# A change to a kernel

A Trainium2 kernel in Tile. Each change is traced through the code before it is run; then its result is given, and at the end why.

## The inputs

From the reference program:

~~~python
kernel_name = 'mk_perceiver_d1_seqx_r2_7116a6'
~~~

The reference program's inputs, by name, type and shape:

~~~text
x: float32 [1, 512, 512]
ctx_1024: float32 [1, 8192, 512]
L0_xattn_gamma_x: float32 [512]
L0_xattn_beta_x: float32 [512]
L0_xattn_gamma_l: float32 [512]
L0_xattn_beta_l: float32 [512]
L0_xattn_Wq: float32 [512, 512]
L0_xattn_Wkv: float32 [512, 1024]
L0_xattn_Wo: float32 [512, 512]
L0_attn_Wq: float32 [8, 512, 512]
L0_attn_bq: float32 [8, 512]
L0_attn_Wk: float32 [8, 512, 512]
L0_attn_bk: float32 [8, 512]
L0_attn_Wv: float32 [8, 512, 512]
L0_attn_bv: float32 [8, 512]
L0_attn_Wo: float32 [8, 512, 512]
L0_attn_bo: float32 [8, 512]
L0_attn_ln1_s: float32 [8, 512]
L0_attn_ln1_b: float32 [8, 512]
L0_attn_Wf1: float32 [8, 512, 2048]
L0_attn_bf1: float32 [8, 2048]
L0_attn_Wf2: float32 [8, 2048, 512]
L0_attn_bf2: float32 [8, 512]
L0_attn_ln2_s: float32 [8, 512]
L0_attn_ln2_b: float32 [8, 512]
L0_ffn_controller: float32 [512, 16, 4]
L0_ffn_f1: float32 [512, 16, 4, 64]
L0_ffn_f2: float32 [16, 4, 64, 512]
L0_ffn_bias: float32 [16, 4, 64]
~~~

## The kernel

This version passes the check below.

~~~python
from contextlib import ExitStack
import concourse.bass as bass
import concourse.tile as tile
from concourse import mybir
from concourse._compat import with_exitstack
from concourse.masks import make_identity
F32 = mybir.dt.float32
I32 = mybir.dt.int32
AF = mybir.ActivationFunctionType
ALU = mybir.AluOpType
AX = mybir.AxisListType
PSUM = bass.MemoryType.PSUM
DRAM = bass.MemoryType.DRAM
P = 128
D = 512
DC = D // P
T = 512
TT = T // P
CTX = 8192
BLK = 512
NBLK = CTX // BLK
SPT = 4
NT = NBLK // SPT
NCHUNK = (CTX + T) // P
HD = 64
NPAIR = 4
NL = 8
DFF = 2048
NF = DFF // P
GS = 16
NG = T // GS
NES = 64
SCALE = HD**-0.5
C_GX, C_BX, C_GL, C_BL = 0, 4, 8, 12
C_BQ, C_BK, C_BV = 16, 48, 80
C_BF1 = 112
C_EB = C_BF1 + NL * NF
NCOL = C_EB + NES // 2
R_BO, R_S1, R_B1, R_BF2, R_S2, R_B2 = range(6)
K_ROT, K_MASK, K_GM, K_TIE, K_PICK = 0, 128, 640, 648, 664
NSQ = NES * (P // GS) // P
NC = 664
NK = NC + NSQ * P
@with_exitstack
def perceiver_kernel(
    ctx: ExitStack, tc: tile.TileContext, x, cx, wq_x, wkv_x, wo_x, wq, wk, wv, wo, wf1, wf2,
    ctrl, f1, f2, cols, rows, consts, trig, out,
):
    nc = tc.nc
    def pool(name, bufs, space=None, stack=ctx):
        kw = {} if space is None else {"space": space}
        return stack.enter_context(tc.tile_pool(name=name, bufs=bufs, **kw))
    cpool = pool("const", 1)
    res = pool("res", 1)
    small = pool("small", 4)
    BIGW = DC * 512
    def big_tile(p, name):
        return p.tile([P, BIGW], F32, tag="big", name=name)
    ident = cpool.tile([P, P], F32, name="ident")
    make_identity(nc, ident)
    x_sb = res.tile([P, TT, D], F32, name="x_sb")
    col = cpool.tile([P, NCOL], F32, name="col")
    nc.sync.dma_start(out=col, in_=cols)
    cst = cpool.tile([P, NC], F32, name="cst")
    nc.sync.dma_start(out=cst, in_=consts[:, :NC])
    def rsqrt_of(var, n, eps):
        ve = small.tile([P, n], F32, tag=f"ve{n}", name="ve")
        nc.vector.tensor_scalar(ve, var, eps, None, ALU.add)
        yi = small.tile([P, n], I32, tag=f"yi{n}", name="yi")
        nc.vector.tensor_scalar(yi, ve.bitcast(I32), 1, None, ALU.logical_shift_right)
        vh = small.tile([P, n], F32, tag=f"vh{n}", name="vh")
        nc.vector.tensor_scalar(vh, ve, -0.5, None, ALU.mult)
        yg = small.tile([P, n], I32, tag=f"yg{n}", name="yg")
        nc.vector.tensor_scalar(yg, yi, -1.0, float(0x5F3759DF), ALU.mult, ALU.add)
        y = yg.bitcast(F32)
        for _ in range(3):
            t = small.tile([P, n], F32, tag=f"nt{n}", name="nt")
            if n == 1:
                nc.vector.scalar_tensor_tensor(t, y, y, vh, ALU.mult, ALU.mult)
            else:
                nc.vector.tensor_tensor(t, y, y, ALU.mult)
                nc.vector.tensor_tensor(t, t, vh, ALU.mult)
            y2 = small.tile([P, n], F32, tag=f"ny{n}", name="ny")
            nc.vector.scalar_tensor_tensor(y2, t, 1.5, y, ALU.add, ALU.mult)
            y = y2
        return y
    def moments(src, n):
        mv = small.tile([P, n, 2], F32, tag=f"mv{n}", name="mv")
        for i in range(n):
            st = small.tile([P, 6], F32, tag="st", name="st")
            nc.vector.bn_stats(st, src[:, i, :])
            nc.vector.bn_aggr(mv[:, i, :], st)
        return mv
    def normalize(dst, src, n, eps):
        mv = moments(src, n)
        r = rsqrt_of(mv[:, :, 1], n, eps)
        for i in range(n):
            nc.vector.tensor_scalar(
                dst[:, i, :], src[:, i, :], mv[:, i, 0:1], r[:, i : i + 1], ALU.subtract, ALU.mult
            )
    def weights(p, src, name):
        w = big_tile(p, name)[:, : DC * 512].rearrange("p (c f) -> p c f", c=DC)
        nc.sync.dma_start(out=w, in_=src.rearrange("(c p) f -> p c f", p=P))
        return w
    xa = ExitStack()
    xpool = pool("xattn", 1, stack=xa)
    cbp = pool("x_rows", 4, stack=xa)
    xnp = pool("x_feat", 4, stack=xa)
    kvp = pool("x_kv", 24, stack=xa)
    sp = pool("x_s", 17, stack=xa)
    tmp = pool("x_tmp", 1, stack=xa)
    ps_s = pool("ps_s", 3, PSUM, stack=xa)
    ps_j = pool("ps_j", 2, PSUM, stack=xa)
    ps_m = pool("ps_m", 1, PSUM, stack=xa)
    ps_o = pool("ps_o", 1, PSUM, stack=xa)
    xa.enter_context(tc.manual_schedule(engines={nc.tensor.engine}))
    def rows_tile(name):
        return cbp.tile([P, D], F32, tag="rows", name=name)
    def kv_tile(name):
        return kvp.tile([P, BLK], F32, tag="kv", name=name)
    def bank(name, shape=None):
        return ps_j.tile(shape or [P, BLK], F32, tag="j", name=name)
    def load_rows(tiles, src):
        for t, dst in enumerate(tiles):
            nc.sync.dma_start(out=dst, in_=src[t * P : (t + 1) * P, :])
    mvs, roots = {}, {}
    def moments_of(b, t):
        if t == 0:
            mvs[b] = small.tile([P, TT, 2], F32, tag="mvx", name="mvx")
        st = small.tile([P, 6], F32, tag="st", name="st")
        nc.vector.bn_stats(st, rows_of[b][t])
        nc.vector.bn_aggr(mvs[b][:, t, :], st)
    def roots_of(b):
        roots[b] = rsqrt_of(mvs[b][:, :, 1], TT, 1e-5)
    def centre(b, t):
        src = rows_of[b][t]
        nc.vector.tensor_scalar(
            src, src, mvs[b][:, t, 0:1], roots[b][:, t : t + 1], ALU.subtract, ALU.mult
        )
    def normalizing(b):
        yield from ((moments_of, b, t) for t in range(TT))
        yield (roots_of, b)
        yield from ((centre, b, t) for t in range(TT))
    lat = [rows_tile(f"lat{t}") for t in range(TT)]
    load_rows(lat, x)
    wqx = [kv_tile(f"wqx{c}") for c in range(DC)]
    load_rows(wqx, wq_x)
    wkv = xpool.tile([P, DC, 2 * D], F32, tag="wkv", name="wkv")
    nc.sync.dma_start(out=wkv, in_=wkv_x.rearrange("(c p) f -> p c f", p=P))
    ones = cpool.tile([P, HD], F32, name="ones")
    nc.gpsimd.memset(ones, 1.0)
    qT = xpool.tile([P, NPAIR, T], F32, tag="qT", name="qT")
    oT = [xpool.tile([P, 2, T], F32, tag=f"oT{p}", name=f"oT{p}") for p in range(2)]
    oT += [x_sb[:, 2 * i : 2 * i + 2, :] for i in range(2)]
    H2 = HD // 2
    k_sb, v_sb, xT, part, rows_of, trigs = {}, {}, {}, {}, {}, {}
    def transpose_rows(b, dc, gcol, bcol):
        tiles = rows_of[b]
        pt = bank("pt")
        for t in range(TT):
            nc.tensor.transpose(pt[:, t * P : (t + 1) * P], tiles[t][:, dc * P : (dc + 1) * P], ident)
        xT[b, dc] = xnp.tile([P, BLK], F32, tag="xn", name="xn")
        nc.scalar.activation(
            xT[b, dc], pt, AF.Identity,
            bias=col[:, bcol + dc : bcol + dc + 1], scale=col[:, gcol + dc : gcol + dc + 1],
        )
    def keys_of(b, j):
        pk = bank("pk")
        for dc in range(DC):
            nc.tensor.matmul(
                pk, wkv[:, dc, j * P : (j + 1) * P], xT[b, dc], start=(dc == 0), stop=(dc == DC - 1)
            )
        half = j % 2
        if half == 0:
            for c in ("cos0", "sin0", "sin1", "cos1"):
                part[c] = tmp.tile([P, BLK], F32, tag=c, name=c)
        if b == 0:
            nc.scalar.copy(part["cos" + str(half)], pk)
        else:
            for i, c in enumerate(("cos", "sin")):
                nc.vector.tensor_tensor(part[c + str(half)], pk, trigs[b][:, i, :], ALU.mult)
        if half == 0:
            return
        lo, hi = part["cos0"], part["cos1"]
        if b:
            nc.gpsimd.tensor_tensor(lo, lo, part["sin1"], ALU.subtract)
            nc.gpsimd.tensor_tensor(hi, hi, part["sin0"], ALU.add)
        for p in (j - 1, j):
            k_sb[b, p] = kv_tile(f"k{b}_{p}")
            for h in range(2):
                src = slice((p % 2 * 2 + h) * H2, (p % 2 * 2 + h + 1) * H2)
                for i, half_of in enumerate((lo, hi)):
                    o = h * HD + i * H2
                    nc.sync.dma_start(out=k_sb[b, p][o : o + H2, :], in_=half_of[src, :])
    def values_of(b, t):
        pv = bank("pv")
        for dc in range(DC):
            nc.tensor.matmul(
                pv, xT[b, dc][:, t * P : (t + 1) * P], wkv[:, dc, D:], start=(dc == 0), stop=(dc == DC - 1)
            )
        for p in range(NPAIR):
            if t == 0:
                v_sb[b, p] = kv_tile(f"v{b}_{p}")
            nc.scalar.copy(v_sb[b, p][:, t * P : (t + 1) * P], pv[:, p * P : (p + 1) * P])
    wo_last, x_last = [], []
    def fetch_block(b):
        rows_of[b] = [rows_tile(f"cb{t}") for t in range(TT)]
        load_rows(rows_of[b], cx[(b - 1) * BLK : b * BLK, :])
        trigs[b] = xpool.tile([P, 2, BLK], F32, tag="trig", name="tg", bufs=1)
        nc.sync.dma_start(out=trigs[b], in_=trig[:, b - 1])
    def normalize_block(b):
        for f, *a in normalizing(b):
            f(*a)
    def fetch_last():
        wo_last.extend(rows_tile(f"wo{p}") for p in range(NPAIR))
        load_rows(wo_last, wo_x)
    rows_of[0] = lat
    normalize_block(0)
    normalize_block(0)
    for dc in range(DC):
        transpose_rows(0, dc, C_GL, C_BL)
    fetch_block(1)
    for p in range(NPAIR):
        pk = bank("pq")
        for dc in range(DC):
            nc.tensor.matmul(
                pk, wqx[dc][:, p * P : (p + 1) * P], xT[0, dc], start=(dc == 0), stop=(dc == DC - 1)
            )
        nc.vector.tensor_scalar(qT[:, p, :], pk, SCALE, None, ALU.mult)
    for j in range(DC):
        keys_of(0, j)
        values_of(0, j)
    normalize_block(1)
    STEP = 3
    units, met, k = [], [0] * NPAIR, 0
    while min(met) < NCHUNK:
        p = k % NPAIR
        upto = min(NCHUNK, int(5 + STEP * k)) if k else 4
        if upto > met[p]:
            units.append((p, met[p], upto))
            met[p] = upto
        k += 1
    size = [c1 - c0 for p, c0, c1 in units]
    last_of = {p: max(u for u in range(len(units)) if units[u][0] == p) for p in range(NPAIR)}
    steps = [(u, i) for u, n in enumerate(size) for i in range(n)]
    end = [sum(size[: u + 1]) - 1 for u in range(len(units))]
    todo = {}
    def at(s, f, *a):
        todo.setdefault(s, []).append((f, a))
    need = {}
    for s, (u, i) in enumerate(steps):
        need.setdefault((units[u][1] + i) // TT, s)
    begin = 0
    for b in range(1, NBLK + 1):
        work = [(0.55, transpose_rows, b, dc, C_GX, C_BX) for dc in range(DC)]
        work.append((0.0, fetch_block, b + 1) if b < NBLK else (0.0, fetch_last))
        ahead = list(normalizing(b + 1)) if b < NBLK else []
        for f, j in zip((keys_of, keys_of, values_of, keys_of, keys_of, values_of, values_of, values_of),
                        (0, 1, 0, 2, 3, 1, 2, 3)):
            work.append((3.47, f, b, j))
            if len(work) > 7:
                work += [(0.0, *ahead.pop(0)) for _ in range(min(2, len(ahead)))]
        stop = max(begin + 1, need[b] - 1)
        total, done = sum(c[0] for c in work), 0.0
        for c, f, *a in work:
            at(begin + min(int(done / total * (stop - begin)), stop - begin - 1), f, *a)
            done += c
        begin = stop
    scores, mx, mrow, alpha, mbc, es, po = {}, {}, {}, {}, {}, {}, {}
    def score(u, i):
        p, c0, c1 = units[u]
        b, o = divmod((c0 + i) * P, BLK)
        pc = [ps_s.tile([P, T], F32, tag="s", name="pc") for h in range(2)]
        for h in range(2):
            hs = slice(h * HD, (h + 1) * HD)
            nc.tensor.matmul(pc[h], k_sb[b, p][hs, o : o + P], qT[hs, p, :], start=True, stop=True)
        sc = scores[u, i] = sp.tile([P, 2, T], F32, tag="s", name="sc")
        for h in range(2):
            nc.scalar.copy(sc[:, h, :], pc[h])
            if i == 1:
                if h == 0:
                    mx[u] = xpool.tile([P, 2, T], F32, tag="mx", name="mx")
                nc.vector.tensor_tensor(mx[u][:, h, :], pc[h], scores[u, 0][:, h, :], ALU.max)
            elif i:
                nc.vector.tensor_tensor(mx[u][:, h, :], pc[h], mx[u][:, h, :], ALU.max)
    def maxima(u):
        p = units[u][0]
        new = small.tile([P, 2 * TT], F32, tag="mrow", name="mrow", bufs=8)
        for h in range(2):
            pt = bank("pmx", [P, TT, P])
            for qc in range(TT):
                nc.tensor.transpose(pt[:, qc, :], mx[u][:, h, qc * P : (qc + 1) * P], ident)
            nc.vector.tensor_reduce(new[:, h * TT : (h + 1) * TT], pt, AX.X, ALU.max)
        if p in mrow:
            nc.vector.tensor_tensor(new, new, mrow[p], ALU.max)
            a = alpha[u] = small.tile([P, 2 * TT], F32, tag="alpha", name="alpha", bufs=4)
            nc.vector.tensor_tensor(a, mrow[p], new, ALU.subtract)
            nc.scalar.activation(a, a, AF.Exp)
        mrow[p] = new
    def maxima_rows(u):
        mbc[u] = ps_m.tile([P, 2, T], F32, tag="m", name="mbc")
        m = mrow[units[u][0]]
        for c in range(2 * TT):
            h, qc = divmod(c, TT)
            nc.tensor.transpose(
                mbc[u][:, h, qc * P : (qc + 1) * P], m[:, c : c + 1].to_broadcast([P, P]), ident
            )
    def shrink(u):
        p = units[u][0]
        pa = bank("pa")
        for qc in range(TT):
            for h in range(2):
                c = h * TT + qc
                nc.tensor.matmul(
                    pa[h * HD : (h + 1) * HD, qc * P : (qc + 1) * P],
                    alpha[u][:, c : c + 1].to_broadcast([P, HD]), ident,
                    start=True, stop=True,
                )
        nc.vector.tensor_tensor(
            oT[p], oT[p], pa.unsqueeze(1).to_broadcast([P, 2, T]), ALU.mult
        )
    def exponentials(u, i):
        sc = scores[u, i]
        nc.vector.tensor_tensor(sc, sc, mbc[u], ALU.subtract)
        nc.scalar.activation(sc, sc, AF.Exp)
        if i == 1:
            es[u] = xpool.tile([P, 2, T], F32, tag="es", name="es")
            nc.gpsimd.tensor_tensor(es[u], scores[u, 0], sc, ALU.add)
        elif i:
            nc.gpsimd.tensor_tensor(es[u], es[u], sc, ALU.add)
    def weigh(u, i):
        p, c0, c1 = units[u]
        b, t = divmod(c0 + i, TT)
        if i == 0:
            if u in alpha:
                shrink(u)
            po[u] = ps_o.tile([P, T], F32, tag="o", name="po")
        for h in range(2):
            nc.tensor.matmul(
                po[u][h * HD : (h + 1) * HD, :],
                v_sb[b, p][:, t * P + h * HD : t * P + (h + 1) * HD],
                scores[u, i][:, h, :], start=(i == 0), stop=(i == c1 - c0 - 1),
            )
        if i == c1 - c0 - 1:
            gather(oT[p][:, 0, :], po[u], u)
    outT = {}
    def gather(dst, src, u):
        if u in alpha:
            nc.vector.tensor_tensor(dst, src, dst, ALU.add)
        else:
            nc.scalar.copy(dst, src)
    def sums(u):
        p = units[u][0]
        pd = bank("pd")
        for h in range(2):
            nc.tensor.matmul(pd[h * HD : (h + 1) * HD, :], ones, es[u][:, h, :], start=True, stop=True)
        gather(oT[p][:, 1, :], pd, u)
        if u == last_of[p]:
            outT[p] = kv_tile(f"out{p}")
            nc.vector.reciprocal(oT[p][:, 1, :], oT[p][:, 1, :])
            nc.vector.tensor_tensor(outT[p], oT[p][:, 0, :], oT[p][:, 1, :], ALU.mult)
    for u, n in enumerate(size):
        at(end[u], maxima, u)
        span = size[u + 1] if u + 1 < len(size) else n
        for i in range(n):
            s = end[u] + 2 + i * span // n
            at(s, exponentials, u, i)
            at(s + 2, weigh, u, i)
        at(end[u] + 1 + span + 2, sums, u)
    rank = {exponentials: 3, maxima: 2, maxima_rows: 4, weigh: 5, sums: 6}
    for u in range(len(size)):
        at(end[u] + 1, maxima_rows, u)
    for s in range(max(todo) + 1):
        if s < len(steps):
            score(*steps[s])
        for f, a in sorted(todo.get(s, []), key=lambda e: rank.get(e[0], 1)):
            f(*a)
    x_last.extend(xnp.tile([P, D], F32, tag="xn", name="xl") for t in range(TT))
    load_rows(x_last, x)
    for t in range(TT):
        pc = bank("pc")
        for p in range(NPAIR):
            nc.tensor.matmul(
                pc, outT[p][:, t * P : (t + 1) * P], wo_last[p], start=(p == 0), stop=(p == NPAIR - 1)
            )
        nc.vector.tensor_tensor(x_sb[:, t, :], pc, x_last[t], ALU.add)
    xa.close()
    big = pool("big", 2 * NT)
    fc_ = pool("f_c", 1)
    w_c = fc_.tile([P, DC, NES], F32, name="w_c")
    nc.sync.dma_start(out=w_c, in_=ctrl.rearrange("(c p) e -> p c e", p=P))
    pick = fc_.tile([NES, NSQ, P], F32, name="pick")
    nc.sync.dma_start(
        out=pick, in_=consts[:NES, K_PICK : K_PICK + NSQ * P].rearrange("s (q r) -> s q r", q=NSQ)
    )
    def transpose_into(dst, src, t, space, tag):
        pt = space.tile([P, DC, P], F32, tag=tag, name="pt")
        for dc in range(DC):
            nc.tensor.transpose(pt[:, dc, :], src[:, dc * P : (dc + 1) * P], ident)
        nc.scalar.copy(dst[:, :, t * P : (t + 1) * P], pt)
    with ExitStack() as s_:
        mm = pool("ps_mm", 5, PSUM, stack=s_)
        acc = pool("ps_acc", 3, PSUM, stack=s_)
        cpl = pool("s_cur", 2, stack=s_)
        rpool = pool("s_rows", 1, stack=s_)
        qkv = pool("s_qkv", 2, stack=s_)
        fea = pool("s_fea", 4, stack=s_)
        hpool = pool("s_h", NF, stack=s_)
        H = T // 2
        EARLY = 5
        ncol = rpool.tile([P, C_BV - C_BQ], F32, name="ncol")
        nc.vector.tensor_scalar(ncol, col[:, C_BQ:C_BV], -1.0, None, ALU.mult)
        def elu1(ps, c, e, accum=None):
            m = qkv.tile([P, T], F32, name="m")
            nc.scalar.activation(m, ps, AF.Relu, bias=ncol[:, c - C_BQ : c - C_BQ + 1], scale=-1.0)
            r = qkv.tile([P, T], F32, name="r")
            nc.scalar.activation(r, ps, AF.Relu, bias=col[:, c : c + 1])
            nc.scalar.activation(m, m, AF.Exp, scale=-1.0)
            nc.vector.scalar_tensor_tensor(m, m, -1.0, r, ALU.add, ALU.add)
            if accum is None:
                nc.gpsimd.tensor_scalar(e, m, 1.0, None, ALU.add)
            else:
                nc.vector.tensor_scalar(e, m, 1.0, None, ALU.add, ALU.add, accum_out=accum)
        def feature(ps, w, c0, xT, t0=0, n=T):
            for dc in range(DC):
                nc.tensor.matmul(
                    ps[:, t0 : t0 + n], w[:, dc, c0 : c0 + P], xT[:, dc, t0 : t0 + n],
                    start=(dc == 0), stop=(dc == DC - 1),
                )
        def features(chunks, xT, late, done):
            held = [(mm.tile([P, T], F32, tag="mm", name="ps"), *c) for c in chunks[:EARLY]]
            for t0 in (0, H):
                for i, (ps, w, c0) in enumerate(held):
                    feature(ps, w, c0, xT, t0, H)
                    if t0:
                        done(i, ps)
                if not t0:
                    for t, src in late:
                        transpose_into(xT, src, t, acc, "acc")
            for i, (w, c0) in enumerate(chunks[EARLY:], EARLY):
                ps = mm.tile([P, T], F32, tag="mm", name="ps")
                feature(ps, w, c0, xT)
                done(i, ps)
        def residual(ps, old, bias, mv, i, t):
            g = qkv.tile([P, D], F32, tag="g", name="g", bufs=4)
            nc.vector.tensor_tensor(g, ps, bias, ALU.add)
            nc.scalar.activation(g, g, AF.Gelu_apprx_tanh)
            nc.vector.tensor_tensor(g, g, old[:, t, :], ALU.add)
            st = small.tile([P, 6], F32, tag="st", name="st")
            nc.vector.bn_stats(st, g)
            nc.vector.bn_aggr(mv[:, i, :], st)
            return g
        def norm(g, mv, r, i, new, scale, shift, t):
            nc.vector.scalar_tensor_tensor(g, g, mv[:, i, 0:1], scale, ALU.subtract, ALU.mult)
            nc.vector.scalar_tensor_tensor(new[:, t, :], g, r[:, i : i + 1], shift, ALU.mult, ALU.add)
        cur = cpl.tile([P, TT, D], F32, tag="cur", name="cur0")
        curT = cpl.tile([P, DC, T], F32, tag="curT", name="curT0")
        normalize(cur, x_sb, TT, 1e-5)
        late = []
        for t in range(TT):
            transpose_into(curT, cur[:, t, :], t, acc, "acc")
        s_.enter_context(tc.manual_schedule(engines={nc.tensor.engine}))
        for l in range(NL):
            w_k = weights(big, wk[l], f"wk{l}")
            w_q = weights(big, wq[l], f"wq{l}")
            w_v = weights(big, wv[l], f"wv{l}")
            w_o = weights(big, wo[l], f"wo{l}")
            w_1 = [weights(big, wf1[l][:, i * 512 : (i + 1) * 512], f"w1_{l}_{i}") for i in range(4)]
            w_2 = [weights(big, wf2[l][i * 512 : (i + 1) * 512, :], f"w2_{l}_{i}") for i in range(4)]
            row = []
            for i in range(6):
                rt = rpool.tile([P, D], F32, tag="row", name=f"row{l}_{i}", bufs=9)
                nc.scalar.dma_start(out=rt, in_=rows[l, i].partition_broadcast(P))
                row.append(rt)
            kf, ksum, y, vt = {}, {}, {}, {}
            def taken(i, ps):
                ac = i % DC
                if i < DC:
                    kf[ac] = fea.tile([P, T], F32, tag="k", name="kf")
                    ksum[ac] = small.tile([P, 1], F32, tag="ksum", name="ksum")
                    elu1(ps, C_BK + l * DC + ac, kf[ac], ksum[ac])
                elif i < 2 * DC:
                    qf = fea.tile([P, T], F32, tag="q", name="qf", bufs=2)
                    elu1(ps, C_BQ + l * DC + ac, qf)
                    y[ac] = fea.tile([P, T], F32, tag="y", name="y")
                    nc.vector.tensor_scalar(y[ac], qf, ksum[ac], 1e-6, ALU.mult, ALU.add)
                    nc.vector.reciprocal(y[ac], y[ac])
                    nc.gpsimd.tensor_tensor(y[ac], qf, y[ac], ALU.mult)
                else:
                    c = C_BV + l * DC + ac
                    kvs = small.tile([P, 1], F32, tag="kvs", name="kvs")
                    nc.vector.scalar_tensor_tensor(
                        kf[ac], ps, col[:, c : c + 1], kf[ac], ALU.add, ALU.mult, accum_out=kvs
                    )
                    nc.vector.tensor_scalar(y[ac], y[ac], kvs, None, ALU.mult)
                    vt[ac] = y[ac]
            chunks = [(w, ac * P) for w in (w_k, w_q, w_v) for ac in range(DC)]
            features(chunks, curT, late, taken)
            mid = cpl.tile([P, TT, D], F32, tag="cur", name="mid")
            midT = cpl.tile([P, DC, T], F32, tag="curT", name="midT")
            for t0 in (0, 2):
                po = [acc.tile([P, D], F32, tag="acc", name=f"po_{l}_{t0 + i}") for i in range(2)]
                cuts = (0, DC - 1, DC) if t0 == 0 else (0, DC)
                for a0, a1 in zip(cuts, cuts[1:]):
                    for i in range(2):
                        ts = slice((t0 + i) * P, (t0 + i + 1) * P)
                        for ac in range(a0, a1):
                            nc.tensor.matmul(
                                po[i], vt[ac][:, ts], w_o[:, ac, :], start=(ac == 0), stop=(ac == DC - 1)
                            )
                mv = small.tile([P, 2, 2], F32, tag="mv2", name="mv")
                g = [residual(po[i], cur, row[R_BO], mv, i, t0 + i) for i in range(2)]
                r = rsqrt_of(mv[:, :, 1], 2, 1e-6)
                for i in range(2):
                    norm(g[i], mv, r, i, mid, row[R_S1], row[R_B1], t0 + i)
            for t in range(2):
                transpose_into(midT, mid[:, t, :], t, acc, "acc")
            late = [(t, mid[:, t, :]) for t in (2, 3)]
            hT = {}
            def hidden(fc, ps):
                hT[fc] = hpool.tile([P, T], F32, tag="h", name="h")
                c = C_BF1 + l * NF + fc
                nc.scalar.activation(hT[fc], ps, AF.Gelu_apprx_tanh, bias=col[:, c : c + 1])
            features([(w_1[fc // 4], (fc % 4) * P) for fc in range(NF)], midT, late, hidden)
            cur = cpl.tile([P, TT, D], F32, tag="cur", name="cur")
            curT = cpl.tile([P, DC, T], F32, tag="curT", name="curT") if l + 1 < NL else None
            for t in range(TT):
                pf = acc.tile([P, D], F32, tag="acc", name="pf")
                for fc in range(NF):
                    nc.tensor.matmul(
                        pf, hT[fc][:, t * P : (t + 1) * P], w_2[fc // 4][:, fc % 4, :],
                        start=(fc == 0), stop=(fc == NF - 1),
                    )
                mv = small.tile([P, 1, 2], F32, tag="mv1", name="mv")
                g = residual(pf, mid, row[R_BF2], mv, 0, t)
                norm(g, mv, rsqrt_of(mv[:, :, 1], 1, 1e-6), 0, cur, row[R_S2], row[R_B2], t)
                if l + 1 < NL and t and t < 3:
                    transpose_into(curT, cur[:, t - 1, :], t - 1, acc, "acc")
            late = [(t, cur[:, t, :]) for t in (2, 3)]
        for t in range(TT):
            nc.vector.tensor_tensor(x_sb[:, t, :], x_sb[:, t, :], cur[:, t, :], ALU.add)
    with ExitStack() as f_:
        mm = pool("ps_mmf", 4, PSUM, stack=f_)
        acc = pool("ps_accf", 4, PSUM, stack=f_)
        fp = pool("f", 1, stack=f_)
        ft = pool("f_t", 3, stack=f_)
        fb = pool("f_b", 10, stack=f_)
        w_f1 = [weights(big, f1[:, i * 512 : (i + 1) * 512], f"f1_{i}") for i in range(8)]
        z = big_tile(fb, "z").rearrange("p (t d) -> p t d", t=TT)
        zT = big_tile(fb, "zT").rearrange("p (c t) -> p c t", c=DC)
        perm = fp.tile([NES, T], F32, name="perm")
        selT = [big_tile(fb, f"selT{dc}").rearrange("p (e g) -> p e g", e=NES) for dc in range(DC)]
        w_f2 = [weights(fb if i < 4 else big, f2[i * 512 : (i + 1) * 512, :], f"f2_{i}") for i in range(8)]
        GT = P // GS
        for t in range(TT):
            ts = slice(t * P, (t + 1) * P)
            normalize(z[:, t : t + 1], x_sb[:, t : t + 1], 1, 1e-5)
            transpose_into(zT, z[:, t, :], t, mm, "mm")
            pl = mm.tile([NES, P], F32, tag="mm", name="pl")
            for dc in range(DC):
                nc.tensor.matmul(pl, w_c[:, dc, :], zT[:, dc, ts], start=(dc == 0), stop=(dc == DC - 1))
            lg = ft.tile([NES, GT, GS], F32, name="lg")
            nc.vector.tensor_tensor(
                lg, pl.rearrange("p (g s) -> p g s", s=GS),
                cst[:NES, K_TIE : K_TIE + GS].unsqueeze(1).to_broadcast([NES, GT, GS]), ALU.add,
            )
            gm = ft.tile([NES, GT], F32, name="gm")
            nc.vector.tensor_reduce(gm, lg, AX.X, ALU.max)
            nc.vector.tensor_tensor(
                perm[:, ts].rearrange("p (g s) -> p g s", s=GS), lg,
                gm.unsqueeze(2).to_broadcast([NES, GT, GS]), ALU.is_equal,
            )
            pp = mm.tile([P, NES], F32, tag="mm", name="pp")
            nc.tensor.transpose(pp, perm[:, ts], ident[:NES, :NES])
            bd = ft.tile([P, NES, GT], F32, name="bd")
            nc.vector.tensor_tensor(
                bd, pp.unsqueeze(2).to_broadcast([P, NES, GT]),
                cst[:, K_GM : K_GM + GT].unsqueeze(1).to_broadcast([P, NES, GT]), ALU.mult,
            )
            for dc in range(DC):
                psl = mm.tile([P, NES, GT], F32, tag="mm", name="psl")
                nc.tensor.matmul(
                    psl.rearrange("p e g -> p (e g)"), z[:, t, dc * P : (dc + 1) * P],
                    bd.rearrange("p e g -> p (e g)"), start=True, stop=True,
                )
                eng = nc.scalar.copy if dc % 2 else nc.vector.tensor_copy
                eng(selT[dc].rearrange("p e (g t) -> p e g t", t=TT)[:, :, :, t], psl)
        px = []
        for q in range(NSQ):
            pe = mm.tile([P, T], F32, tag="mm", name="pe")
            nc.tensor.matmul(pe, pick[:, q, :], perm, start=True, stop=True)
            px.append(fp.tile([P, T], F32, name=f"px{q}"))
            nc.vector.tensor_tensor(px[q], pe, cst[:, K_MASK : K_MASK + T], ALU.mult)
        NPR = NES // 2
        PB = 512 // NG
        inn = fp.tile([P, NPR, NG], F32, name="inn")
        it2 = [big_tile(fb, f"it2_{q}").rearrange("p (t d) -> p t d", t=TT) for q in range(NSQ)]
        for bk in range(NPR // PB):
            pi = mm.tile([P, PB, NG], F32, tag="mm", name="pi")
            for k in range(PB):
                for e in range(2):
                    es = 2 * (bk * PB + k) + e
                    for dc in range(DC):
                        nc.tensor.matmul(
                            pi[e * HD : (e + 1) * HD, k, :],
                            w_f1[es // 8][:, dc, (es % 8) * HD : (es % 8 + 1) * HD],
                            selT[dc][:, es, :], start=(dc == 0), stop=(dc == DC - 1),
                        )
            dst = inn[:, bk * PB : (bk + 1) * PB, :]
            bcol = col[:, C_EB + bk * PB : C_EB + (bk + 1) * PB]
            nc.vector.tensor_tensor(dst, pi, bcol.unsqueeze(2).to_broadcast([P, PB, NG]), ALU.add)
            nc.vector.tensor_scalar(dst, dst, 0.0, None, ALU.max)
        for o in range(NES // 8):
            pis = [mm.tile([P, D], F32, tag="mm", name=f"pis{e}") for e in range(2)]
            for k in range(4):
                for e in range(2):
                    hs = slice(e * HD, (e + 1) * HD)
                    nc.tensor.matmul(
                        pis[e][k * NG : (k + 1) * NG, :], inn[hs, 4 * o + k, :], w_f2[o][hs, k, :],
                        start=True, stop=True,
                    )
            for e in range(2):
                it = ft.tile([P, D], F32, name="it", bufs=6)
                (nc.scalar.copy if e else nc.vector.tensor_copy)(it, pis[e])
                j = 2 * (o % 2) + e
                for t in range(TT):
                    (nc.sync if e else nc.gpsimd).dma_start(
                        out=it2[o // 2][j * NG : (j + 1) * NG, t, :],
                        in_=it.rearrange("(r t) d -> t r d", t=TT)[t],
                    )
        po = [acc.tile([P, D], F32, tag="acc", name=f"po_f{t}") for t in range(TT)]
        for q in range(NSQ):
            for t in range(TT):
                nc.tensor.matmul(
                    po[t], px[q][:, t * P : (t + 1) * P], it2[q][:, t, :], start=(q == 0), stop=(q == NSQ - 1)
                )
        for t in range(TT):
            y = ft.tile([P, D], F32, name="y")
            nc.vector.tensor_tensor(y, po[t], x_sb[:, t, :], ALU.add)
            nc.sync.dma_start(out=out[t * P : (t + 1) * P, :], in_=y)
def _constants():
    import numpy as np
    f = np.float32
    c = np.zeros((P, NK), f)
    for m in range(P):
        lo = m % HD < HD // 2
        c[m + HD // 2 if lo else m - HD // 2, K_ROT + m] = -1.0 if lo else 1.0
    rows = np.arange(P)
    c[:, K_MASK : K_MASK + T] = np.arange(T)[None, :] // GS % (P // GS) == rows[:, None] % (P // GS)
    c[:, K_GM : K_GM + P // GS] = np.arange(P // GS)[None, :] == rows[:, None] // GS
    c[:, K_TIE : K_TIE + GS] = np.linspace(0.0, 1e-6, GS).astype(f)
    j, k = rows // NG, rows % NG // (P // GS)
    for q in range(NSQ):
        c[8 * (2 * q + j // 2) + j % 2 + 2 * k, K_PICK + q * P + rows] = 1.0
    inv = (f(1.0) / np.power(f(10000.0), np.arange(0, HD, 2, dtype=f) / f(HD))).astype(f)
    theta = np.arange(CTX, dtype=f)[None, :] * inv[rows % (HD // 2)][:, None]
    trig = np.stack([np.cos(theta), np.sin(theta)], 1).astype(f)
    trig = trig.reshape(P, 2, NBLK, BLK).transpose(0, 2, 1, 3)
    return c, np.ascontiguousarray(trig)
def kernel(**inputs):
    import numpy as np
    import concourse.bacc as bacc
    from concourse.bass_utils import run_bass_kernel_spmd
    a = {k: np.asarray(v) for k, v in inputs.items()}
    xa, at, ff = ({k[len(s):]: v for k, v in a.items() if k.startswith(s)} for s in ("L0_xattn_", "L0_attn_", "L0_ffn_"))
    def by_feature(v):
        return v.reshape(-1, P).T
    cols = np.concatenate(
        [by_feature(v) for v in (
            xa["gamma_x"], xa["beta_x"], xa["gamma_l"], xa["beta_l"],
            at["bq"], at["bk"], at["bv"], at["bf1"], ff["bias"],
        )], axis=1,
    )
    rows = np.stack([at[k] for k in ("bo", "ln1_s", "ln1_b", "bf2", "ln2_s", "ln2_b")], axis=1)
    consts, trig = _constants()
    halves = np.arange(D).reshape(2, 4, 2, HD // 2).transpose(0, 2, 1, 3).reshape(D)
    halves = np.concatenate([halves, D + np.arange(D)])
    send = {
        "x": a["x"].reshape(T, D), "cx": a["ctx_1024"].reshape(CTX, D),
        "wq_x": xa["Wq"], "wkv_x": xa["Wkv"][:, halves], "wo_x": xa["Wo"],
        "wq": at["Wq"], "wk": at["Wk"], "wv": at["Wv"], "wo": at["Wo"], "wf1": at["Wf1"], "wf2": at["Wf2"],
        "ctrl": ff["controller"].reshape(D, NES), "f1": ff["f1"].reshape(D, NES * HD),
        "f2": ff["f2"].reshape(NES * HD, D),
        "cols": cols, "rows": rows, "consts": consts, "trig": trig,
    }
    nc = bacc.Bacc("TRN2", target_bir_lowering=False, num_devices=1)
    arrays, args = {}, []
    for name, v in send.items():
        v = np.ascontiguousarray(v)
        arrays[f"in_{name}"] = v
        args.append(
            nc.dram_tensor(f"in_{name}", v.shape, mybir.dt.from_np(v.dtype), kind="ExternalInput").ap()
        )
    out = nc.dram_tensor("out_0", (T, D), F32, kind="ExternalOutput")
    args.append(out.ap())
    with tile.TileContext(nc) as tc:
        perceiver_kernel(tc, *args)
    r = run_bass_kernel_spmd(nc, [arrays], core_ids=[0])
    return r.results[0]["out_0"].reshape(1, T, D)
~~~

## The check

Each version is built for the chip and then run in the instruction-level simulator with its race detector on. The run must end, and the outputs must be finite and agree with the reference within bounds. A version can fail by a data race, a semaphore race, a deadlock, NaN or inf, wrong values, a read of memory that it has not written, or a refusal by the build. The simulator fills memory that was never written with NaN and refuses most reads of bytes that still belong to an earlier tile. Tile gives a tile its slot at its first write; tiles of one tag take their slots in the order in which the code first writes them, while other ready work may be reordered; a deadlock over slots is found when the kernel is built. The race detector takes semaphore waits and drains, with what follows from them, as order. Queue order serves between TensorE's matmuls and transposes, except in the row-tile case below; on another engine it does not order a compute instruction's write after an earlier compute instruction's read, whatever the distance. It also counts as data races, when nothing orders them, two engines on one PSUM bank and 32-partition quadrant, reads included; two matmuls from different row tiles of one tiling mode into one bank and quadrant; and two Pool instructions in which different Q7 cores both read or both write the same 16 partitions, the cores being counted from each operand's start partition. A wait on an engine's compute instruction covers its earlier compute instructions. Most reads of SBUF or PSUM bytes last written under another tensor's name are refused, padding included.

## Change 1, to the kernel above

~~~diff
--- before.py
+++ after.py
@@ -107,7 +107,7 @@
     cbp = pool("x_rows", 4, stack=xa)
     xnp = pool("x_feat", 4, stack=xa)
     kvp = pool("x_kv", 24, stack=xa)
-    sp = pool("x_s", 17, stack=xa)
+    sp = pool("x_s", 15, stack=xa)
     tmp = pool("x_tmp", 1, stack=xa)
     ps_s = pool("ps_s", 3, PSUM, stack=xa)
     ps_j = pool("ps_j", 2, PSUM, stack=xa)
@@ -235,7 +235,7 @@
     units, met, k = [], [0] * NPAIR, 0
     while min(met) < NCHUNK:
         p = k % NPAIR
-        upto = min(NCHUNK, int(5 + STEP * k)) if k else 4
+        upto = min(NCHUNK, int(3 + STEP * k)) if k else 4
         if upto > met[p]:
             units.append((p, met[p], upto))
             met[p] = upto
~~~

### Trace

1. The diff, in order.
 - Hunk 1: pool `x_s` (tag `s`, the `[P, 2, T]` score tiles, 4096 B per partition each) goes from 17 slots to 15, giving back 8 KiB.
 - Hunk 2: `upto` becomes `3 + STEP * k`. This alters `units`, `size`, `end`, `need`, and so most `at(...)` steps.

2. Units rerun by hand, with NCHUNK = 68.
 - k=0: p0 0..4. k=1: p1 0..6. k=2: p2 0..9. k=3: p3 0..12. k=4: p0 4..15 (11). k=5: p1 6..18 (12). k=6: p2 9..21 (12).
 - Each unit up to k=21 then has 12 chunks (p1 54..66).
 - k=22: p2 57..68 (11). k=23: p3 8 chunks. k=24: p0 5. k=25: p1 66..68 (2).
 - The sum is 4+6+9+12+11+17·12+11+8+5+2 = 272 = 4·68, so every chunk is covered once.

3. Does a last unit of size 2 leave `mx` or `es` unset? Both are created at `i == 1`, which exists, and `po` starts at i=0 and stops at i=1. Closed.

4. Does production of keys keep ahead? `need[1]` is chunk 4, first met in unit 1 at i=4, step 8. `need[2]` is chunk 8, unit 2 i=8, step 18, so block 2 has its work placed from step 7 to 15. `stop = need[b] - 1` puts each block before its first score. That ordering holds.

5. Score-tile lifetime. Tile j = (u, i) is first written by `nc.scalar.copy(sc[:, h, :], pc[h])` at step j, and last read by `weigh` at `end[u] + 2 + i*span//n + 2`. The distance is n + 3 - i + floor(i·span/n).
 - u0: at most 8. u1: 11. u2 (n=9, span 12): 14. u3 (12, 11): 15 at i=0. u4 (11, 12): 14.
 - u5 onward (12, 12): 15 for every i.
 - The earlier version had 17 for unit 3 at i=0 (n=14), then 16 at most, and 15 in the steady state, against 17 slots.

6. What does a distance equal to the slot count mean? In step s, `score` comes first, so its copy needs the slot of tile s-15, freed by the `weigh` of that same step. TensorE is under `manual_schedule`, so its order is the code's. The score matmuls need only `ps_s` banks, so they can run ahead of the copy. The wait is harmless if nothing on TensorE between score(s) and weigh(s-15) depends on that copy.

7. What lies between them? The ranks are 1 for keys, values and transposes, `maxima` 2, `exponentials` 3, `maxima_rows` 4, `weigh` 5. `maxima(u)` is placed at `end[u]` and transposes `mx[u]` on TensorE. Its input includes the last update, `nc.vector.tensor_tensor(mx[u][:, h, :], pc[h], mx[u][:, h, :], ALU.max)`, for the score of this very step.

8. Does that update depend on the copy? It does not read `sc` when i > 1, which suggests independence. That is incomplete: copy (ScalarE) and max (VectorE) both read the PSUM tile `pc[h]`, which fills one bank. The Trainium skill, on PSUM bank collisions, says that two engines on one bank and quadrant collide, reads against reads included. Tile serializes such a pair in one tensor, and the copy is written first. So the max waits for the copy.

9. Does a tight tile fall on an `end` step? The ends are 3, 9, 18, 30, 41, 53, 65.
 - Unit 3, i=0: tile 19, weigh at step 34, not an end.
 - Unit 5, i=8: tile 53 - 3 = 50, weigh at 53 + 2 + 8 + 2 = 65 = `end[6]`. It does.

10. Step 65 in full. Tiles 51..64 are live (14), tile 50 holds the fifteenth slot, and tile 49 was released in step 64. The copy for tile 65 waits for weigh(5, 8). That matmul stands behind `maxima(6)`'s transposes on TensorE. Those wait for `mx[6]` with chunk 65. That max waits for the copy on `pc[0]`. The ring is closed: copy → weigh → transpose → max → copy. Reordering ScalarE or VectorE work cannot break it, since every edge is a dependence, a slot, or the fixed TensorE order.

11. Why did the earlier numbers escape? At its end steps the wanted tile is s-17. Its one distance of 17 belongs to unit 3 i=0, whose weigh falls 4 steps after `end[3]`, while the next end is 13 steps after. In the steady state tile s-17 was released two steps before.

12. Weighing. Space shrinks, shapes stay legal and coverage is complete. The slot ring at step 65 is certain on every schedule and appears while slots are assigned, before any simulation. The forecast is a deadlock found by the build.

Verdict before the run: it deadlocks (chance of passing: 7 in 100).

### Result

The version deadlocked.

~~~text
DeadlockException: Deadlock detected!
Tile tg_2363 (needed by I-2364, InstDMACopy from kernel.py::210) is waiting for a slot of tag 'trig' of pool 'xattn' (bufs=1); all of that tag's slots are held by tg_1953.
Tile sc_2343 (needed by I-2344, InstTensorCopy from kernel.py::279) is waiting for a slot of tag 's' of pool 'x_s' (bufs=15); all of that tag's slots are held by sc_1898, sc_1912, sc_1975, sc_1989, sc_2039, sc_2070, sc_2085, sc_2120, sc_2170, sc_2184, sc_2231, sc_2256, sc_2270, sc_2294, sc_2308.
Tile cb0_2909 (needed by I-2913, InstDMACopy from kernel.py::125) is waiting for a slot of tag 'rows' of pool 'x_rows' (bufs=4); all of that tag's slots are held by cb0_2355, cb1_2356, cb2_2357, cb3_2358.
If the tiles on a line above must be live at the same time, raise bufs= for their tag or give some of them another tag.
  line 696, in kernel: with tile.TileContext(nc) as tc:
~~~

## Trying a fix

Steps 9 and 10 found this ring: `sc_2343` is the score tile of step 65, and the fifteen listed holders include the one that `weigh(5, 8)` must free. The `tg_2363` and `cb0_2909` waits are likely knock-ons. Placing `weigh` one step earlier keeps 15 slots.

~~~diff
--- before.py
+++ after.py
@@ -366,5 +366,5 @@
             s = end[u] + 2 + i * span // n
             at(s, exponentials, u, i)
-            at(s + 2, weigh, u, i)
+            at(s + 1, weigh, u, i)
         at(end[u] + 1 + span + 2, sums, u)
     rank = {exponentials: 3, maxima: 2, maxima_rows: 4, weigh: 5, sums: 6}
~~~

The longest distance falls from 15 to 14, so at step 65 the matmul freeing tile 50 stands in step 64, before the transposes of `maxima(6)`. Each `weigh` still follows its exponentials, and the last of a unit precedes the next unit's first, so `ps_o` with one slot stays safe. The first tile also waits for `es`, released by `sums` at `end[u] + 3`, one step before reuse. The changed tail and the 24 `kv` slots remain the risk. Chance of passing: 88 in 100.

The patched version passed the check.

The run confirms that the build orders every instruction, that the values agree with the reference within bounds and that no race is reported; the patched version was not run on a chip. The patch cures the fault for the check, keeping 15 slots and the new units. It gives up one of the two steps between `exponentials` and `weigh`. A sixteenth slot, or ranking `weigh` before `maxima`, should also break the ring; neither was run.

## Why change 1 failed

The rule comes from the code: with as many slots as steps from a tile's first write to its last read, the copy of a step waits for that step's own `weigh`. That deadlocks where other TensorE work placed between them needs the copy. Before the change, 17 slots left two steps to spare in the steady state, and the one distance of 17 ended on no unit's last step.

On a chip. The build stops while the instructions are being ordered, so no program exists and nothing reaches a chip.

The trace in hindsight. The forecast was right, by the right cause. Steps 5, 8, 9 and 10 decided it. The "chunk 65" of step 10 is a slip of wording: the chunk scored at step 65 is chunk 20, the last of unit 6 (9..21). The edge in step 8, max after copy through the shared PSUM bank, rests on Tile's serialization and the message does not name it. The patched version passed with that edge left in place, which fits the ring but does not show the edge by itself.

To carry over. When a pool is cut to the longest step distance of its tiles, or below it, under a fixed TensorE order, look for a step where other TensorE work, placed before the releasing matmul, depends on the write that waits for the slot. Here that happens only where the release of a tile with a distance of 15 falls on a unit's last step.
